# A change to a kernel

A Trainium2 kernel in raw Bass. Each change is traced through the code before it is run; then its result is given, and at the end why.

## The inputs

From the reference program:

~~~python
kernel_name = 'mk_adj_ffn_d4_adj_256_16a8cf'
~~~

The reference program's inputs, by name, type and shape:

~~~text
x: float32 [2708, 256]
adj: float32 [2708, 2708]
L0_gnn_W: float32 [256, 512]
L0_ffn_router_w: float32 [32, 256]
L0_ffn_router_b: float32 [32]
L0_ffn_W1: float32 [32, 256, 64]
L0_ffn_b1: float32 [32, 64]
L0_ffn_W2: float32 [32, 64, 256]
L0_ffn_b2: float32 [32, 256]
L1_gnn_W1: float32 [256, 256]
L1_gnn_b1: float32 [256]
L1_gnn_W2: float32 [256, 256]
L1_gnn_b2: float32 [256]
L1_gnn_W3: float32 [256, 256]
L1_gnn_b3: float32 [256]
L1_gnn_g1: float32 [256]
L1_gnn_be1: float32 [256]
L1_gnn_g2: float32 [256]
L1_gnn_be2: float32 [256]
L1_gnn_g3: float32 [256]
L1_gnn_be3: float32 [256]
L1_ffn_gate_w: float32 [256, 8]
L1_ffn_gate_b: float32 [8]
L1_ffn_W1: float32 [8, 256, 512]
L1_ffn_b1: float32 [8, 512]
L1_ffn_W2: float32 [8, 512, 256]
L1_ffn_b2: float32 [8, 256]
L2_gnn_W_proj: float32 [256, 256]
L2_gnn_b_proj: float32 [256]
L2_gnn_W_gcn: float32 [256, 256]
L2_gnn_b_gcn: float32 [256]
L2_ffn_Wg: float32 [256, 8]
L2_ffn_bg: float32 [8]
L2_ffn_bias: float32 [8]
L2_ffn_W1: float32 [8, 256, 512]
L2_ffn_b1: float32 [8, 512]
L2_ffn_W2: float32 [8, 512, 256]
L2_ffn_b2: float32 [8, 256]
L3_gnn_Wm: float32 [256, 256]
L3_gnn_al: float32 [64]
L3_gnn_ar: float32 [64]
L3_ffn_sW1: float32 [256, 256]
L3_ffn_sb1: float32 [256]
L3_ffn_sW2: float32 [256, 128]
L3_ffn_sb2: float32 [128]
L3_ffn_sW3: float32 [128, 256]
L3_ffn_sb3: float32 [256]
L3_ffn_eW1: float32 [4, 256, 128]
L3_ffn_eb1: float32 [4, 128]
L3_ffn_eW2: float32 [4, 128, 64]
L3_ffn_eb2: float32 [4, 64]
L3_ffn_eW3: float32 [4, 64, 256]
L3_ffn_eb3: float32 [4, 256]
L3_ffn_gW: float32 [256, 4]
L3_ffn_gb: float32 [4]
~~~

## The kernel

This version passes the check below. Parts that the changes do not touch are left out, as marked.

~~~python
from contextlib import ExitStack
import numpy as np
import concourse.bass as bass
from concourse import mybir
F32 = mybir.dt.float32
F16 = mybir.dt.float16
ALU = mybir.AluOpType
ACT = mybir.ActivationFunctionType
AX = mybir.AxisListType
N = 2708
D = 256
P = 128
# ... lines 13 to 16 left out
CW = 452
NC = CH * CW
# ... lines 19 to 46 left out
_ROWS = {}
_at = 0
for _name, _n in (("router_b", E0), ("L1_b1", D), ("L1_b2", D), ("L1_b3", D), ("gate_b", E1), ("bg", E1),
                  ("bias", E1), ("gb", E3), ("sb3", D)):
    _ROWS[_name] = (_at, _n)
    _at += _n
NROWS = _at
# ... lines 54 to 61 left out
def build(nc, io):
    ctx = ExitStack()
    with ctx:
        def sb(name, shape, dt=F32):
            return ctx.enter_context(nc.sbuf_tensor(name, shape, dt))
        def sem(name):
# ... lines 68 to 70 left out
        XX = sb("XX", [P, KT * D])
# ... lines 72 to 77 left out
        XH = XX[:, 0:NP].bitcast(F16).rearrange("p (f n) -> p f n", f=FT)
        XL = XX[:, NP:2 * NP].bitcast(F16).rearrange("p (f n) -> p f n", f=FT)
        HAh = R2[:, 0:KT * HS // 2].bitcast(F16).rearrange("p (k d) -> p k d", d=HS)
        HAl = R2[:, KT * HS // 2:KT * (HS + D) // 2].bitcast(F16).rearrange("p (k d) -> p k d", d=D)
        HBh = XX[:, 0:KT * P].bitcast(F16).rearrange("p (k d) -> p k d", d=D)
        HBl = XX[:, KT * P:KT * D].bitcast(F16).rearrange("p (k d) -> p k d", d=D)
# ... lines 84 to 89 left out
        yg2 = BIG[:, YG:YG + 2048].rearrange("p (u a n) -> p u a n", u=4, a=2)
        gbe = BIG[:, YG:YG + 1536].rearrange("p (l w n) -> p l w n", l=3, w=2)
        etmp = BIG[:, YG + 1536:YG + 2048].rearrange("p (u n) -> p u n", u=2)
# ... lines 93 to 99 stand in the diff
        many_f = sb("many_f", [P, 4])
        cnt = sb("cnt", [P, KT])
        bits = sb("bits", [P, 4, 1], U32)
        room = sb("room", [P, 2, 1])
# ... lines 104 to 113 stand in the diff
        lt = sb("lt", [P, P], F16)
        one2 = sb("one2", [P, P], F16)
        ident16 = sb("ident16", [P, P], F16)
# ... lines 117 to 123 stand in the diff
        lane16 = sb("lane16", [P, P], F16)
        tile16 = sb("tile16", [P, JMAX], F16)
        pos1 = sb("pos1", [P, 1])
        which = sb("which", [P, 2 * KT], F16)
# ... lines 128 to 151 left out
        ps = ctx.enter_context(nc.psum_tensor("ps", [P, 8, 512], F32))
# ... lines 153 to 170 left out
        diag = XX[:, 0:14 * P].rearrange("p (q c) -> p q c", c=P)
# ... lines 172 to 195 left out
        class Stage:
            def __init__(self, kind, **totals):
                self.kind, self.base = kind, {}
                for n, total in totals.items():
                    key = (kind, n)
                    if key not in sems:
                        sems[key], counts[key] = sem(f"{kind}_{n}"), 0
# ... lines 203 to 214 left out
        class Own:
            def __init__(self, name):
                self.sem, self.n = sem(name), 0
            def inc(self, op):
                op.then_inc(self.sem, 1)
                self.n += 1
                return self.n
        dv, ac, po = Own("dve_own"), Own("act_own"), Own("pool_own")
# ... lines 223 to 229 left out
            return pe.matmul(out, al, bh, start=False, stop=stop)
        LC = Stage("const", ld=0, v=0, p=0, id=0, x0=0, x1=0, x2=0, x3=0)
        small = [(cols[:, :], "cols"), (rowsf[:, :], "rows"), (b2f[:, :], "b2"), (sel2[:, :], "sel2"),
# ... lines 233 to 239 stand in the diff
            for c, (a, b) in enumerate(XCH):
                sp.dma_start(xT[:, :, 2 * a * P:2 * b * P], io["xT"][:, :, 2 * a * P:2 * b * P]).then_inc(LC[f"x{c}"], 16)
                if c == 0:
# ... lines 243 to 249 stand in the diff
            pool.iota(itmp[:, 256:257], [[1, 1]], base=1, channel_multiplier=1).then_inc(LC["p"], 1)
        def const_first(v):
            v.memset(eps[:, :], LN_EPS).then_inc(LC["v"], 1)
            v.memset(mhalf[:, :], -0.5).then_inc(LC["v"], 1)
            v.memset(HAh[:, :, D:D + 1], 1.0).then_inc(LC["v"], 1)
            v.memset(onesf[:, :], 1.0).then_inc(LC["v"], 1)
# ... lines 256 to 262 stand in the diff
            v.tensor_copy(which[:, :], itmp[:, 0:2 * KT]).then_inc(LC["v"], 1)
# ... lines 264 to 276 stand in the diff
            def __init__(self, src, hi, lo, n, width):
                self.src, self.hi, self.lo, self.n, self.width = src, hi, lo, n, width
                self.base, self.other = wblocks[0], others[0] // 4
                wblocks[0] += n
# ... lines 281 to 283 left out
            def sp(self, sp):
                for b in range(self.n):
# ... lines 286 to 288 left out
                    sp.dma_start(wstage[:, m % 4, 0:self.width], self.src[:, self.at(b)]).then_inc(WS[f"ld{m % 4}"], 16)
            def act(self, act, first=0, last=None):
                for b in range(first, self.n if last is None else last):
                    m = self.base + b
                    act.wait_ge(WS[f"ld{m % 4}"], 16 * (m // 4 - self.other) + 16)
                    act.activation(self.hi[:, self.at(b)], wstage[:, m % 4, 0:self.width], ACT.Copy).then_inc(WS["hi"], 1)
            def pool(self, pool):
                for b in range(self.n):
                    m = self.base + b
                    pool.wait_ge(WS["hi"], m + 1)
                    pool.tensor_tensor(self.lo[:, self.at(b)], wstage[:, m % 4, 0:self.width], self.hi[:, self.at(b)],
                                       ALU.subtract).then_inc(WS["lo"], 1)
        def fsplit(n):
            return BIG[:, 0:n // 2].bitcast(F16), BIG[:, n // 2:n].bitcast(F16)
        class FromMemory:
            def __init__(self, i, hi, lo, n):
                self.i, self.parts, self.n, self.done = i, (hi, lo), n, []
            def sp(self, sp, sem):
                for c in range(4):
                    at = slice(c * self.n // 4, (c + 1) * self.n // 4)
                    for h in range(2):
                        sp.dma_start(self.parts[h][:, at], later[self.i - 1, h, :, at]).then_inc(sem, 16)
# ... lines 311 to 314 left out
        class LaterWeights:
# ... lines 316 to 319 left out
            raw = XX[:, 0:6 * ST].rearrange("p (u n) -> p u n", u=6)
            cut = XX[:, 6 * ST:10 * ST].bitcast(F16).rearrange("p (u h n) -> p u h n", u=4, h=2)
# ... lines 322 to 328 left out
            def raw_weights(self, b):
                return io["f2"][:, self.at(b)] if b < self.N else io["f3"][:, self.at(b - self.N)]
# ... lines 331 to 335 left out
            def load(self, sp, s, g):
                for b in (2 * g, 2 * g + 1):
                    if b >= 6:
                        sp.wait_ge(WS["lo"], self.base + b - 5)
                    sp.dma_start(self.raw[:, b % 6, :], io["f1"][:, self.at(b)]).then_inc(s[self.LD[b % 6]], 16)
# ... lines 341 to 345 left out
            def high(self, act, s, g):
                for b in (2 * g, 2 * g + 1):
                    s.wait(act, self.LD[b % 6], 16 * (b // 6) + 16)
                    s.wait(act, f"w{b % 4}", 16 * (b // 4))
                    act.activation(self.cut[:, b % 4, 0, :], self.raw[:, b % 6, :], ACT.Copy).then_inc(WS["hi"], 1)
            def low(self, pool):
                for b in range(self.N):
                    m = self.base + b
                    pool.wait_ge(WS["hi"], m + 1)
                    pool.tensor_tensor(self.cut[:, b % 4, 1, :], self.raw[:, b % 6, :], self.cut[:, b % 4, 0, :], ALU.subtract)\
# ... lines 356 to 368 left out
        def root_act(act, q, n, s):
            k = ac.inc(act.activation(nrt[:, 5, q:q + n], mvt[:, q:q + n, 1], ACT.Ln, bias=eps[:, 0:1]))
            act.wait_ge(ac.sem, k)
            act.activation(nrt[:, 0, q:q + n], nrt[:, 5, q:q + n], ACT.Exp, scale=-0.5).then_inc(s["le"], 1)
        def root_pool(pool, q, n, s):
            k = po.inc(pool.tensor_scalar(nrt[:, 5, q:q + n], mvt[:, q:q + n, 1], LN_EPS, None, ALU.add))
            pool.wait_ge(po.sem, k)
            pool.tensor_tensor(nrt[:, 0, q:q + n], nrt[:, 5, q:q + n], mhalf[:, 0:n], ALU.pow).then_inc(s["le"], 1)
        def newton(v, q, n, last=True):
            r = nrt[:, 0, q:q + n]
            k = dv.inc(v.scalar_tensor_tensor(nrt[:, 1, q:q + n], mvt[:, q:q + n, 1], LN_EPS, r, ALU.add, ALU.mult))
            v.wait_ge(dv.sem, k)
            k = dv.inc(v.scalar_tensor_tensor(nrt[:, 2, q:q + n], nrt[:, 1, q:q + n], -0.5, r, ALU.mult, ALU.mult))
            v.wait_ge(dv.sem, k)
# ... lines 383 to 385 left out
            v.wait_ge(dv.sem, dv.inc(op))
# ... lines 387 to 390 left out
        def wait_all(v):
            v.wait_ge(dv.sem, dv.n)
# ... lines 393 to 397 left out
        def low_half(v, s, j, b):
            s.wait(v, "xh", j + 1)
            v.tensor_tensor(xtp[:, j % 2, 1, :, :], ps[:, b, :].rearrange("p (q c) -> p q c", q=4), xtp[:, j % 2, 0, :, :],
                            ALU.subtract).then_inc(s["xl"], 1)
        def aggregates(v, s, i, k):
            v.wait_ge(dv.sem, k)
# ... lines 404 to 427 left out
        class S0:
# ... lines 429 to 432 left out
            def pe(self, pe):
                s = self.st
                w = [z[:, 0:4 * D].rearrange("p (s f d) -> p f s d", s=2, f=FT) for z in (WH, WLo)]
                pe.wait_ge(LC["id"], 16)
                def turn_in(j):
                    for c, (a, b) in enumerate(XCH):
                        if j == a:
                            pe.wait_ge(LC[f"x{c}"], 16)
# ... lines 441 to 467 left out
            def act(self, act, beside):
                s = self.st
                act.preload_act_table_set("natural_log_exp_and_others")
                act.wait_ge(LC["v"], 3)
                def rows_in(i):
                    s.wait(act, "tx", i + 1)
                    act.activation(x[:, pair(i), :], bank2(2 + i % 2), ACT.Copy).then_inc(s["xe"], 1)
                rows_in(0)
                for i in range(PR + 4):
# ... lines 477 to 479 left out
                    if 0 <= j < PR:
                        s.wait(act, "mm", j + 1)
                        b = 4 + 2 * (j % 2)
                        act.activation(HAh[:, pair(j), 0:D], ps[:, b:b + 2, D:2 * D], ACT.Copy).then_inc(s["hh"], 1)
# ... lines 484 to 497 left out
            def dve(self, v, beside):
                s = self.st
                const_first(v)
                for i in range(PR + 5):
                    k = None
                    j = i - 5
                    if 0 <= j < PR:
# ... lines 505 to 507 left out
                        v.tensor_tensor(HAl[:, pair(j), :], ps[:, b:b + 2, D:2 * D], HAh[:, pair(j), 0:D], ALU.subtract)\
# ... lines 509 to 521 left out
        class C0:
# ... lines 523 to 537 left out
            def pe(self, pe, beside):
                s = self.st
                after(pe, self.experts, W[1])
                a0, n0 = _ROWS["L1_b1"]
                def linear(j):
                    s.wait(pe, "xl", j + 1)
                    s.wait(pe, "hl", j - 1)
                    for a in range(2):
                        out = ps[:, 4 + j % 2, a * D:(a + 1) * D]
# ... lines 547 to 554 stand in the diff
                        linear(i - 3)
                    if 0 <= i - 1 < PR:
                        turns(pe, s, i - 1, 2 + (i - 1) % 2)
                    if i >= 6:
                        beside.early(pe, i - 6)
            def act(self, act):
                s = self.st
                for i in range(PR + 4):
                    j = i - 4
                    if 0 <= j < PR:
                        s.wait(act, "mm", j + 1)
                        act.activation(nrow[:, pair(j), :], bank2(4 + j % 2), ACT.Copy).then_inc(s["nn"], 1)
# ... lines 567 to 578 left out
            def dve(self, v):
# ... lines 580 to 591 left out
                for i in range(PR + 5):
                    j = i - 5
                    if 0 <= j < PR:
                        s.wait(v, "hh", j + 1)
                        for a in range(2):
                            t = 2 * j + a
                            op = v.scalar_tensor_tensor(HAl[:, t, :], ps[:, 4 + j % 2, a * D:(a + 1) * D], dinv[:, t:t + 1],
                                                        HAh[:, t, 0:D], ALU.mult, ALU.subtract)
# ... lines 600 to 618 left out
        def take_two(v, s, i):
            for t in (2 * i, 2 * i + 1):
                v.wait_ge(s[f"d{t % 4}"], s.at(f"d{t % 4}") + 16 * (t // 4) + 16)
                m = LAST if t == KT - 1 else P
                k = dv.inc(v.scalar_tensor_tensor(x[0:m, t, :], yg2[0:m, t % 4, 0, :], sm[0:m, 0, t, :], x[0:m, t, :],
                                                  ALU.mult, ALU.add))
            v.wait_ge(dv.sem, k)
# ... lines 626 to 630 left out
        class C1:
            GR = -(-PR // 2)
# ... lines 633 to 686 left out
            def act(self, act, filter):
# ... lines 688 to 690 left out
                for i in range(PR + 9):
                    j = i - 8
                    if 0 <= j < PR:
                        s.wait(act, "mm", j + 1)
                        act.activation(HAh[:, pair(j), 0:D], bank2(6 + j % 2), ACT.Copy).then_inc(s["hh"], 1)
# ... lines 696 to 704 left out
                    if 0 <= j < PR and (j % 2 == 1 or j == PR - 1):
# ... lines 706 to 715 left out
                        act.activation(self.h2[:, g % 2, 0, :, 0:n, :], self.th[:, :, 0:n * P].rearrange("p m (t c) -> p m t c", c=P),
                                       ACT.Copy).then_inc(s["h2h"], 1)
# ... lines 718 to 723 left out
            def dve(self, v, filter):
                s = self.st
                after(v, *self.before)
                for i in range(PR + 10):
# ... lines 728 to 751 left out
                    if 0 <= j < PR and (j % 2 == 1 or j == PR - 1):
# ... lines 753 to 755 left out
                        v.tensor_tensor(self.h2[:, g % 2, 1, :, 0:n, :], self.th[:, :, 0:n * P].rearrange("p m (t c) -> p m t c", c=P),
                                        self.h2[:, g % 2, 0, :, 0:n, :], ALU.subtract).then_inc(s["h2l"], 1)
                    if i == PR + 2:
                        filter.square(v, 0)
        class C2:
# ... lines 761 to 817 left out
            def columns(self, dst, j):
                return dst[:, :, 2 * j * P:2 * (j + 1) * P].rearrange("p f (a c) -> p a f c", a=2)
            def tile(self, b):
                return ps[:, b, :].rearrange("p (a f c) -> p a f c", a=2, f=FT)
            def act(self, act):
                s = self.st
                after(act, self.experts)
                for i in range(PR + 4):
                    j = i - 4
                    if 0 <= j < PR:
                        s.wait(act, "mm", j + 1)
                        act.activation(x[:, pair(j), :], bank2(4 + j % 2), ACT.Copy).then_inc(s["hh"], 1)
                    k = {6: (0,), 7: (1, 2), 8: (3,), 9: (4, 5), 10: (6,), 11: (7,)}.get(i, ())
                    for z in k:
                        c, h = self.SPREAD[z]
                        s.wait(act, "fm", z + 1)
                        act.activation(GAT.first(h)[:, c * CW:(c + 1) * CW], ps[:, 7, 0:CW], ACT.Copy, scale=-0.8)\
                           .then_inc(s["nn"], 1)
                    j = i - 2
                    if 0 <= j < PR:
                        s.wait(act, "tx", j + 1)
                        act.activation(self.columns(xT, j), self.tile(j % 2), ACT.Copy).then_inc(s["xe"], 1)
                        s.wait(act, "t", j + 1)
                        act.activation(self.columns(XH, j), self.tile(2 + j % 2), ACT.Copy).then_inc(s["xh"], 1)
# ... lines 842 to 846 left out
            def dve(self, v):
                s = self.st
                after(v, self.experts)
                for i in range(PR + 3):
# ... lines 851 to 853 left out
                    if 0 <= j < PR:
                        s.wait(v, "xh", j + 1)
                        v.tensor_tensor(self.columns(XL, j), self.tile(2 + j % 2), self.columns(XH, j), ALU.subtract)\
# ... lines 857 to 871 left out
        class Rows:
# ... lines 873 to 891 left out
                             start=f == 0, stop=f == FT - 1)
                mm.then_inc(s["lg"], 1)
            def bias(self, pe, s):
# ... lines 895 to 902 stand in the diff
                dv.inc(v.tensor_copy(gbias[:, 0:self.E], ps[:, 7, PR * self.E:(PR + 1) * self.E]))
            def high(self, act, s, t, turned):
                s.wait(act, "rs", t + 1)
# ... lines 906 to 911 left out
                act.activation(row[:, t % 3, 0:D], yln[:, t % 4, :], ACT.Copy).then_inc(s["rh"], 1)
            def low(self, v, s, t):
                s.wait(v, "rh", t + 1)
                v.tensor_tensor(row[:, t % 3, D:2 * D], yln[:, t % 4, :], row[:, t % 3, 0:D], ALU.subtract).then_inc(s["rl"], 1)
            def away(self, act, s, t, turned):
                s.wait(act, "t", turned + t + 1)
                s.wait(act, "lg", t - 3)
                act.activation(xt[:, t % 4, :, :].rearrange("p q c -> p (q c)"), ps[:, 2 + t % 2, 0:D].bitcast(F16), ACT.Copy)\
                   .then_inc(s["xv"], 1)
                act.dma_start(xrows[t * P:(t + 1) * P, :], row[:, t % 3, :]).then_inc(s[f"sr{t % 3}"], 16)
        def statistics(v, s, t, q):
            k = stats(v, x[:, t, :], q)
            v.wait_ge(dv.sem, k)
# ... lines 925 to 929 left out
        class P0:
            def __init__(self, flow):
                self.rows = Rows(E0, 4 * D, ["router_b"])
                self.st = Stage("seq", **{f"d{4 + u}": 16 * len(range(u, KT, 3)) for u in range(3)},
                                **{f"w{u}": 16 * len(range(u, KT, 4)) for u in range(4)},
                                hi=KT, lo=KT, used=KT, ev=KT, ag=KT, le=KT, t=KT, zp=1, **Rows.totals())
# ... lines 936 to 938 left out
                self.freed = [self.st.end(n) for n in ("used", "w0", "w1", "w2", "w3")]
            def pool(self, pool):
                zero_tail(pool, self.st)
            def load(self, sp, t):
                s = self.st
                dst = aslot(4 + t % 3)
                cols = min(P, NC - t * P)
                src = io["adjT"].rearrange("(k p) i -> p k i", p=P)[:, :, t * P:t * P + cols]
                sp.dma_start(dst[:, :, 0:cols], src).then_inc(s[f"d{4 + t % 3}"], 16)
# ... lines 948 to 954 left out
            def pe(self, pe):
                s, rows = self.st, self.rows
                for t in range(KT):
# ... lines 958 to 971 left out
                    mm.then_inc(s["used"], 1)
# ... lines 973 to 975 left out
            def early_high(self, act, t, h):
                self.st.wait(act, f"d{4 + t % 3}", 16 * (t // 3) + 16)
                ks = slice(h * KT // 2, (h + 1) * KT // 2)
                op = act.activation(pslot(t % 4)[:, 0, ks], aslot(4 + t % 3)[:, ks], ACT.Copy)
# ... lines 980 to 988 left out
            def act(self, act):
                s, rows = self.st, self.rows
                def split(t):
# ... lines 992 to 994 left out
                    if t >= 4:
                        s.wait(act, "used", t - 3)
                        s.wait(act, f"w{t % 4}", 16 * (t // 4))
                    act.activation(pslot(t % 4)[:, 0], aslot(4 + t % 3), ACT.Copy).then_inc(s["hi"], 1)
# ... lines 999 to 1007 left out
            def dve(self, v):
                s, rows = self.st, self.rows
                def split(t):
                    s.wait(v, "hi", t + 1)
                    v.tensor_tensor(pslot(t % 4)[:, 1], aslot(4 + t % 3), pslot(t % 4)[:, 0], ALU.subtract).then_inc(s["lo"], 1)
                def take(t):
                    acc = ps[:, t % 2, :]
                    s.wait(v, "used", t + 1)
                    v.tensor_copy(degs[:, t:t + 1], acc[:, D:D + 1])
                    k = dv.inc(v.tensor_scalar(rdt[:, 0, t % 4:t % 4 + 1], acc[:, D:D + 1], 1.0, None, ALU.add))
                    v.wait_ge(dv.sem, k)
                    k = dv.inc(v.reciprocal(rdt[:, 1, t % 4:t % 4 + 1], rdt[:, 0, t % 4:t % 4 + 1]))
                    v.wait_ge(dv.sem, k)
# ... lines 1021 to 1037 left out
        class P1:
            def __init__(self, flow, free, kept):
                self.rows = Rows(E1, 6 * D, ["gate_b"])
                T3 = 3 * KT
                self.st = Stage("seq", **{f"d{u}": 16 * T3 // 6 for u in range(6)}, d6=16 * KT, cb=KT,
                                used=T3, e1=T3, ev=T3, ag=T3 + KT, le=T3 + KT, ny=2 * KT, xh=2 * KT, xl=2 * KT, sq=2 * KT, mm=2 * KT,
                                hh=2 * KT, hl=2 * KT, t=T3, **LATER.totals(), dg=14, gm=4, gb=4, **Rows.totals())
# ... lines 1045 to 1048 left out
                self.freed = [self.st.end(n) for n in ("used", "rl", "cb", "w0", "w1", "w2", "w3")]
                self.counted = [self.st.end("cb")]
            def sp(self, sp):
                s = self.st
                after(sp, self.free, self.kept)
                for n in range(3 * KT + 3):
                    if n < 6:
                        self.flow.st.wait(sp, "ta", (2, 4, 6, 8, 9, 10)[n])
                    s.wait(sp, "used", n - 5)
# ... lines 1058 to 1064 left out
                    if n == 2 or n % 3 == 2 and n > 5:
                        c = max(n - 5, 0) // 3
                        s.wait(sp, "cb", c)
                        sp.dma_start(BIG[:, 6 * SLOT:7 * SLOT], io["adj"][c * P:(c + 1) * P, :]).then_inc(s["d6"], 16)
            def early(self, pe, j):
# ... lines 1070 to 1074 left out
                for n in range(2):
                    for k in (2 * j, 2 * j + 1):
                        mm = three(pe, ps[:, n, :], pslot(n), k, h, l, D, k == 0, k == KT - 1)
                    if j == PR - 1:
                        mm.then_inc(s["used"], 1)
            def pe(self, pe):
# ... lines 1081 to 1098 left out
                def linear(m):
                    s.wait(pe, "sq", m + 1)
                    s.wait(pe, "hl", m - 1)
                    out = ps[:, 4 + m % 2, 0:D]
                    for f in range(FT):
# ... lines 1104 to 1111 stand in the diff
                for n in range(2, T3):
                    p, t = n // KT, n % KT
                    s.wait(pe, f"d{n % 6}", 16 * (n // 6) + 16)
# ... lines 1115 to 1143 left out
                    mm.then_inc(s["used"], 1)
# ... lines 1145 to 1147 left out
            def act(self, act):
                s, rows = self.st, self.rows
                def raw(m):
                    s.wait(act, "used", m + 1)
# ... lines 1152 to 1158 left out
                def high(m):
                    s.wait(act, "ny", m + 1)
                    s.wait(act, "t", m - 2)
                    act.activation(row[:, m % 3, 0:D], nrow[:, m % KT, :], ACT.Copy).then_inc(s["xh"], 1)
                def turned(m):
                    s.wait(act, "t", m + 1)
                    s.wait(act, "mm", m - 3)
                    act.activation(xt[:, m % 4, :, :].rearrange("p q c -> p (q c)"), ps[:, 2 + m % 2, 0:D].bitcast(F16), ACT.Copy)\
                       .then_inc(s["sq"], 1)
                for i in range(3):
# ... lines 1169 to 1175 stand in the diff
                    if m % KT and m > 2:
                        right(m - 1)
                    s.wait(act, "ag", m + 1)
# ... lines 1179 to 1202 left out
            def dve(self, v):
# ... lines 1204 to 1206 left out
                for c in [n for two in names for n in two] + ["b_gcn"]:
                    for f in range(FT):
                        a = _COLS[c] + f
# ... lines 1210 to 1216 stand in the diff
                    v.tensor_tensor(nrow[:, t, :], nrow[:, t, :], etmp[:, m % 2, :], ALU.add).then_inc(s["ev"], 1)
                    s.wait(v, "ev", m + 1)
                def right(m):
                    t, (h, l) = m % KT, self.H[m // KT + 1]
                    s.wait(v, "hh", m + 1)
                    v.scalar_tensor_tensor(l[:, t, :], ps[:, 4 + m % 2, 0:D], dinv[:, t:t + 1], h[:, t, 0:D], ALU.mult, ALU.subtract)\
                     .then_inc(s["hl"], 1)
                def norm(m, q):
                    t, i = m % KT, m // KT
                    k = dv.inc(v.scalar_tensor_tensor(yln[:, t % 4, :], nrow[:, t, :], mvt[:, q, 0:1], gbe[:, i, 0, :],
                                                      ALU.subtract, ALU.mult))
                    v.wait_ge(dv.sem, k)
# ... lines 1229 to 1234 left out
                for m in range(2 * KT):
# ... lines 1236 to 1239 left out
                    v.wait_ge(dv.sem, k)
# ... lines 1241 to 1244 left out
                    v.wait_ge(dv.sem, dv.inc(newton(v, q, 1, last=False)))
# ... lines 1246 to 1248 left out
                    v.tensor_tensor(row[:, m % 3, D:2 * D], nrow[:, t, :], row[:, m % 3, 0:D], ALU.subtract).then_inc(s["xl"], 1)
# ... lines 1250 to 1255 left out
                for t in range(KT + 1):
                    m, q = 2 * KT + t, 4 + t % 4
                    if t < KT:
                        add(m)
                        k = stats(v, nrow[:, t, :], q)
                        v.wait_ge(dv.sem, k)
# ... lines 1262 to 1265 left out
                    if t < KT:
                        s.wait(v, "le", 2 * KT + 2 * t + 1)
                        v.wait_ge(dv.sem, dv.inc(newton(v, q, 1, last=False)))
                        v.wait_ge(dv.sem, dv.inc(norm(m, q)))
                        v.wait_ge(dv.sem, dv.inc(v.tensor_tensor(x[:, t, :], x[:, t, :], nrow[:, t, :], ALU.add)))
# ... lines 1271 to 1277 left out
        class P2:
            def __init__(self, flow, free, top):
                self.rows = Rows(E1, 4 * D, ["bg", "bias"])
                self.st = Stage("seq", **{f"d{4 + u}": 16 * len(range(u, KT, 3)) for u in range(3)}, r=KT, nn=KT, zp=1,
                                hi=KT, lo=KT, used=KT, ev=KT, ag=KT, le=KT, t=KT, **Rows.totals())
# ... lines 1283 to 1285 left out
                self.freed = [self.st.end("used")]
            def sp(self, sp):
# ... lines 1288 to 1297 left out
                with sp.Else():
                    loads(io["adjT"])
            def pe(self, pe):
                s, rows = self.st, self.rows
                for t in range(KT):
# ... lines 1303 to 1306 left out
                    for k in range(KT):
                        if t == 0 and k % 2 == 0:
                            self.flow.st.wait(pe, "hl", k // 2 + 1)
                        if t == 3 and k == 2:
                            rows.bias(pe, s)
                        if t >= 3 and k == 6:
                            rows.turn(pe, s, t - 3, 0)
# ... lines 1314 to 1321 stand in the diff
            def pool(self, pool):
                s = self.st
                for t in range(KT + 1):
                    if t >= 1:
# ... lines 1326 to 1333 left out
            def first_part(self, act, t):
                s = self.st
                s.wait(act, "nn", t + 1)
                s.wait(act, "used", t - 3)
                act.activation(pslot(t % 4)[:, 0], aslot(4 + t % 3), ACT.Copy).then_inc(s["hi"], 1)
# ... lines 1339 to 1358 left out
            def dve(self, v):
                s, rows = self.st, self.rows
                def split(t):
                    s.wait(v, "hi", t + 1)
                    v.tensor_tensor(pslot(t % 4)[:, 1], aslot(4 + t % 3), pslot(t % 4)[:, 0], ALU.subtract).then_inc(s["lo"], 1)
# ... lines 1364 to 1368 left out
                for t in range(KT + 2):
                    if 1 <= t <= KT:
                        s.wait(v, "used", t)
# ... lines 1372 to 1386 left out
        class Route:
# ... lines 1388 to 1399 left out
            def sp(self, sp):
# ... lines 1401 to 1406 left out
                if self.A == 1:
                    sp.dma_start(selE, io["selE"]).then_inc(self.st["sel"], 16)
                else:
                    b2 = io["b2"][0:self.E, self.i * D:(self.i + 1) * D].rearrange("(o e) d -> o e d", o=1)
                    sp.dma_start(b2rows.rearrange("p (e d) -> p e d", d=D), b2.to_broadcast([P, self.E, D])).then_inc(self.st["sel"], 16)
# ... lines 1412 to 1460 left out
            def dve(self, v):
                s, E, A, J = self.st, self.E, self.A, self.J
                shape = [P, KT, E]
                def link(op):
                    v.wait_ge(dv.sem, dv.inc(op))
# ... lines 1466 to 1582 left out
        class Degrees:
# ... lines 1584 to 1586 left out
            def pool(self, pool):
                self.st.wait(pool, "d", 1)
                pool.tensor_tensor(dinv[:, :], degs[:, :], mhalf[:, 0:1].to_broadcast([P, KT]), ALU.pow).then_inc(self.st["r"], 1)
            def dve(self, v):
# ... lines 1591 to 1594 left out
                v.wait_ge(dv.sem, dv.inc(v.tensor_tensor(dtmp[:, 0, :], degs[:, :], dinv[:, :], ALU.mult)))
                k = dv.inc(v.scalar_tensor_tensor(dtmp[:, 1, :], dtmp[:, 0, :], -0.5, dinv[:, :], ALU.mult, ALU.mult))
                v.wait_ge(dv.sem, k)
                v.scalar_tensor_tensor(dinv[:, :], dtmp[:, 1, :], 1.5, dinv[:, :], ALU.add, ALU.mult).then_inc(s["ok"], 1)
        class Many:
# ... lines 1600 to 1611 left out
            def answer(self, v):
                s = self.st
                s.wait(v, "ar", 1)
                v.wait_ge(dv.sem, dv.inc(v.tensor_scalar(many_f[:, 2:3], many_f[:, 1:2], float(TOPK_ROWS), None, ALU.is_gt)))
                v.tensor_copy(many[:, :], many_f[0:1, 2:3]).then_inc(s["ok"], 1)
        def with_bias(v, s, e, out, both, done):
            k = dv.inc(v.tensor_tensor(out, both[:, 0:D], b2rows[:, dyn(e * D, D)], ALU.add))
            v.wait_ge(dv.sem, k)
# ... lines 1620 to 1627 left out
        class Experts0:
# ... lines 1629 to 1703 left out
            def act(self, act):
# ... lines 1705 to 1712 left out
                def hidden(j):
# ... lines 1714 to 1721 left out
                    act.activation(hh[:, u, 0:1, :], hact[:, u, 0:1, :], ACT.Copy).then_inc(s["hi"], 1)
# ... lines 1723 to 1732 left out
            def dve(self, v):
                s, J = self.st, self.J
                def low(j):
                    u = j % 2
                    s.wait(v, "hi", j + 1)
                    v.tensor_tensor(hl[:, u, 0:1, :], hact[:, u, 0:1, :], hh[:, u, 0:1, :], ALU.subtract).then_inc(s["lo"], 1)
# ... lines 1739 to 1748 left out
        class Experts:
# ... lines 1750 to 1779 left out
            def weights_high(self, act, b):
# ... lines 1781 to 1783 left out
                act.activation(LATER.cut[:, b % 4, 0, :], LATER.raw[:, b % 4, :], ACT.Copy).then_inc(s["rh"], 1)
# ... lines 1785 to 1863 left out
            def act(self, act):
# ... lines 1865 to 1872 left out
                def hidden(q):
# ... lines 1874 to 1883 left out
                    act.activation(hh2[:, u, :, :], hact2[:, u, :, :], ACT.Copy).then_inc(s["hi"], 1)
# ... lines 1885 to 1894 left out
            def dve(self, v, between=None):
# ... lines 1896 to 1899 left out
                def low(q):
                    u = q % 2
                    s.wait(v, "hi", q + 1)
                    v.tensor_tensor(hl2[:, u, :, :], hact2[:, u, :, :], hh2[:, u, :, :], ALU.subtract).then_inc(s["lo"], 1)
# ... lines 1904 to 1919 left out
        class TopRows:
# ... lines 1921 to 1930 left out
            def sp(self, sp):
                s = self.st
                with self.branch(sp):
                    with sp.Fori(0, KT) as t:
                        sp.dma_start(self.A, io["adj"][dyn(t * P, P), :]).then_inc(s["ld"], 16)
# ... lines 1936 to 1957 left out
            def dve(self, v):
# ... lines 1959 to 1962 left out
                with self.branch(v), v.Fori(0, KT) as t:
# ... lines 1964 to 1970 left out
                    v.wait_ge(s["ld"], 16 * t + 16)
# ... lines 1972 to 2008 left out
        class GAT:
# ... lines 2010 to 2023 left out
            scored = sem("scored")
# ... lines 2025 to 2034 left out
            def early_sp(self, sp, route):
                after(sp, route)
                sp.dma_start(R2[:, 0:512].rearrange("p (i d) -> p i d", i=2), io["al"]).then_inc(self.st["al"], 16)
            def scores(self, v):
# ... lines 2039 to 2062 left out
                for f in range(FT):
                    k = dv.inc(v.tensor_copy(self.reph[:, f, :, :], every[:, f, 0].to_broadcast(wide)))
                    v.wait_ge(dv.sem, k)
# ... lines 2066 to 2080 left out
            def steps(self, eng, x, body, after_step={}, first={}, near_end=None):
                n0 = KT * x
# ... lines 2083 to 2099 left out
            def pe(self, pe, near_end):
# ... lines 2101 to 2111 left out
                for x in range(3):
                    def body(n, k, u, turn):
# ... lines 2114 to 2130 left out
                        mm.then_inc(s["used"], 1)
                    self.steps(pe, x, body, first={1: turn_scores}, near_end=near_end)
            def release(self, act, x):
                s = self.st
                act.wait_ge(s["used"], KT * (x + 1))
# ... lines 2136 to 2139 left out
                for p in range(2):
                    act.activation(self.NUM[:, p, :].rearrange("p (c n) -> p c n", c=2), ps[:, 2 * p:2 * p + 2, 0:CW],
                                   ACT.Copy).then_inc(s["ev"], 1)
# ... lines 2143 to 2148 left out
            def spread(self, act, x, heads=range(HEADS)):
                s = self.st
                act.wait_ge(s["nt"], 2 * x + 2)
                for h in heads:
                    src, dst = self.halves(h)
                    for d in dst:
                        act.activation(self.IB[d, h // 2, :], self.INV[src], ACT.Copy).then_inc(s["sp"], 1)
            def act(self, act):
# ... lines 2157 to 2173 left out
                def body(n, k, u, turn):
                    if not (isinstance(n, int) and n < 2):
                        act.wait_ge(s["used"], n - 1)
# ... lines 2177 to 2179 left out
                    act.activation(self.G[:, u, 4 * HF:].rearrange("p (h c) -> p h c", h=HEADS),
                                   zp[:, dyn(HEADS * k, HEADS)].rearrange("p (h o) -> p h o", o=1).to_broadcast([P, HEADS, 32]),
                                   ACT.Copy).then_inc(s["gg"], 1)
# ... lines 2183 to 2185 left out
            def pool(self, pool):
# ... lines 2187 to 2189 left out
                def spread(x):
                    cols = slice(x * THIRD, (x + 1) * THIRD)
                    for i, tile in enumerate(self.Qb(x)):
                        q = q_dram[2 * i:2 * i + 2, cols].rearrange("(o h) n -> o h n", o=1)
                        pool.dma_start(tile, q.to_broadcast([P, 2, THIRD])).then_inc(s[f"q{x}"], 16)
# ... lines 2195 to 2200 left out
                pool.wait_ge(s["used"], 3 * KT)
                for z in (cwh, cwl):
                    pool.memset(z, 0.0).then_inc(s["pad"], 1)
            def take(self, v, x):
                s = self.st
                v.wait_ge(s["used"], KT * (x + 1))
                v.tensor_scalar(self.DEN.rearrange("p (c n) -> p c n", c=2), ps[:, 4:6, 0:CW], 1e-37, None, ALU.max)\
                 .then_inc(s["den"], 1)
            def refine(self, v, x):
# ... lines 2210 to 2213 left out
                v.scalar_tensor_tensor(self.INV, self.DEN, 2.0, self.INV, ALU.subtract, ALU.mult).then_inc(s["nt"], 1)
# ... lines 2215 to 2237 left out
            def dve(self, v):
# ... lines 2239 to 2263 left out
                link(v.tensor_tensor(er3, er3, M, ALU.subtract))
# ... lines 2265 to 2270 left out
                def body(n, k, u, turn, x):
                    v.wait_ge(s[f"a{u}"], turn * 16 + 16)
                    if not (isinstance(n, int) and n < 2):
                        v.wait_ge(s["used"], n - 1)
# ... lines 2275 to 2291 left out
        class Tail:
            GT = CW // 4
            GR = 8
# ... lines 2295 to 2308 left out
            def __init__(self, gat):
                self.ln = Stage("seq", mean=CH, d=CH, sq=CH, var=CH, sd=2 * CH, rs=CH, nt=2 * CH, y=CH, hi=CH, lo=CH, d4=32)
                self.gate = Stage("seq", lg=CH, t=CH, xv=3, cw=3, fm=3, a=12, tr=CH, rh=CH, rl=CH, gb=1, gm=1)
# ... lines 2312 to 2316 left out
            def sp(self, sp):
                n, s, out = self.ln, self.st, sem("out_done")
# ... lines 2319 to 2321 left out
                for c in range(CH):
                    s.wait(sp, "ev", c + 1)
                    sp.dma_start(io["out"][:, :, chunk(c)], xT[:, :, chunk(c)]).then_inc(out, 16)
# ... lines 2325 to 2331 left out
            def mean(self, pe, c):
# ... lines 2333 to 2337 left out
                    n.wait(pe, "d", c)
                    g.wait(pe, "rl", c // 2 * 2)
                for f in range(FT):
                    mm = pe.matmul(ps[:, self.spots(c)[0], 0:CW], meanf, xT[:, f, chunk(c)], start=f == 0, stop=f == FT - 1)
# ... lines 2342 to 2349 stand in the diff
            def var(self, pe, c):
                n = self.ln
                n.wait(pe, "sq", c + 1)
                if c > 1:
# ... lines 2354 to 2360 left out
            def pe(self, pe):
# ... lines 2362 to 2419 left out
                for c in range(CH):
# ... lines 2421 to 2436 left out
                    mm.then_inc(s["bc"], 1)
                    s.wait(pe, "ev", c)
                    for f in range(FT):
# ... lines 2440 to 2447 stand in the diff
                        first_layer(c + 1)
                    s.wait(pe, "lo", c * 9 + 9)
                    for f in range(FT):
# ... lines 2451 to 2453 left out
            def act(self, act):
# ... lines 2455 to 2467 left out
                def high(c):
                    n.wait(act, "y", c + 1)
                    act.activation(XH[:, :, chunk(c)], self.d_[:, c % 2, :, :], ACT.Copy).then_inc(n["hi"], 1)
# ... lines 2471 to 2475 left out
                def gate_high(x):
                    act.wait_ge(self.gat.st["pad"], 3)
                    for c in (2 * x, 2 * x + 1):
                        g.wait(act, "tr", c + 1)
                        act.activation(cwh[0:self.E, chunk(c)], ps[0:self.E, 5 - c % 2, 0:CW], ACT.Copy).then_inc(g["rh"], 1)
# ... lines 2481 to 2486 left out
                act.activation(self.gbias, ps[0:self.E, 6, CW:CW + 1], ACT.Copy).then_inc(g["gb"], 1)
# ... lines 2488 to 2494 left out
                g.wait(act, "gb", 1)
                spread = [(0, 7), (0, 8), (1, 0), (1, 1)]
                for c in range(CH):
                    even, more = c % 2 == 0, c // 2 + 1 < CH // 2
                    for i in range(9):
# ... lines 2500 to 2511 left out
                        act.activation(self.hi[:, i, :], src, ACT.Copy).then_inc(s["hi"], 1)
# ... lines 2513 to 2538 left out
            def dve(self, v):
                n, g, s, gat, E, GT, GR = self.ln, self.gate, self.st, self.gat, self.E, self.GT, self.GR
                shape = [GT, GR, E]
                def link(op):
                    v.wait_ge(dv.sem, dv.inc(op))
# ... lines 2544 to 2551 left out
                def scale(c):
# ... lines 2553 to 2557 left out
                    v.scalar_tensor_tensor(self.sd_[:, u, :], self.r2_[:, u, :], 3.0, self.sd_[:, u, :],
                                           ALU.subtract, ALU.mult).then_inc(n["nt"], 1)
# ... lines 2560 to 2563 left out
                def low(c):
                    n.wait(v, "hi", c + 1)
                    v.tensor_tensor(XL[:, :, chunk(c)], self.d_[:, c % 2, :, :], XH[:, :, chunk(c)], ALU.subtract).then_inc(n["lo"], 1)
                def gates(x):
# ... lines 2568 to 2582 left out
                    v.tensor_tensor(M, L, bc(m1), ALU.subtract).then_inc(g["a"], 1)
# ... lines 2584 to 2590 left out
                    v.tensor_tensor(ex, m2, m1, ALU.subtract).then_inc(g["a"], 1)
# ... lines 2592 to 2598 left out
                def gate_low(x):
                    for c in (2 * x, 2 * x + 1):
                        g.wait(v, "rh", c + 1)
                        v.tensor_tensor(cwl[0:E, chunk(c)], ps[0:E, 5 - c % 2, 0:CW], cwh[0:E, chunk(c)], ALU.subtract).then_inc(g["rl"], 1)
# ... lines 2603 to 2615 left out
                for c in range(CH):
                    even, more = c % 2 == 0, c // 2 + 1 < CH // 2
                    for i in range(9):
# ... lines 2619 to 2625 left out
                        v.tensor_tensor(self.lo[:, i, :], src, self.hi[:, i, :], ALU.subtract).then_inc(s["lo"], 1)
# ... lines 2627 to 2786 left out
    for n, E, H in ((0, E0, H0), (1, E1, H1), (2, E1, H1)):
# ... lines 2788 to 2827 left out
def kernel(**inputs):
# ... lines 2829 to 2832 left out
    io = {k[3:]: nc.dram_tensor(k, v.shape, mybir.dt.from_np(v.dtype), kind="ExternalInput").ap()
          for k, v in arrays.items()}
    io["out"] = nc.dram_tensor("out_xT", (P, FT, NC), F32, kind="ExternalOutput").ap()
# ... lines 2836 to 2839 left out
~~~

## The check

Each version is built for the chip and then run in the instruction-level simulator with its race detector on. The run must end, and the outputs must be finite and agree with the reference within bounds. A version can fail by a data race, a semaphore race, a deadlock, NaN or inf, wrong values, a read of memory that it has not written, or a refusal by the build. The simulator fills memory that was never written with NaN and refuses most reads of bytes that still belong to an earlier tile.

## Change 1, to the kernel above

~~~diff
--- before.py
+++ after.py
@@ -93,7 +93,7 @@
         gv = BIG[:, YG + 512:YG + 512 + 5 * KT * HEADS].rearrange("p (i n) -> p i n", i=5)
         selE = BIG[:, 16384:16384 + E0 * P // 2].bitcast(F16)
         b2rows = BIG[:, 16384:16384 + E1 * D]
-        rowsf = XX[0:1, 0:NROWS]
+        rowsf = XX[0:2, 0:NROWS]
         b2f = XX[:, NROWS:NROWS + 4 * D]
         itmp = XX[:, NROWS + 4 * D:NROWS + 4 * D + 512].bitcast(I32)
         many = sb("many", [1, 1], I32)
@@ -104,10 +104,11 @@
         WH = sb("WH", [P, WL], F16)
         WLo = sb("WLo", [P, WL], F16)
         cols = sb("cols", [P, NCOLS])
-        rowh = sb("rowh", [1, NROWS], F16)
-        rowl = sb("rowl", [1, NROWS], F16)
-        bgh = sb("bgh", [1, D], F16)
-        bgl = sb("bgl", [1, D], F16)
+        rowp = sb("rowp", [2, NROWS], F16)
+        rowl = XX[0:2, NROWS:NROWS + NROWS // 2].bitcast(F16)
+        bgp = sb("bgp", [2, D], F16)
+        bgl = sb("bgl", [2, D], F16)
+        pick = sb("pick", [2, 2])
         b2h = sb("b2h", [P, 4, D], F16)
         b2l = sb("b2l", [P, 4, D], F16)
         sel2 = sb("sel2", [P, 2 * P], F16)
@@ -117,7 +118,7 @@
         iota = sb("iota", [1, JMAX])
         ident = sb("ident", [P, P])
         onesf = sb("onesf", [P, P])
-        ones16 = sb("ones16", [1, 512], F16)
+        ones16 = sb("ones16", [2, 512], F16)
         rev = sb("rev", [P, E0])
         eps = sb("eps", [P, 1])
         mhalf = sb("mhalf", [P, 2])
@@ -233,7 +234,7 @@
                  (lt[:, :], "lt"), (one2[:, :], "one2"), (ident16[:, :], "ident16"),
                  (iota[:, :], "iota"), (rev[:, :], "rev"), (ones16[:, :], "ones16")]
         XCH = [(0, 3), (3, 6), (6, 9), (9, 11)]
-        CONST_DVE = 17
+        CONST_DVE = 21
         LC.done = [(LC["ld"], 16 * len(small)), (LC["v"], CONST_DVE)]
         def first_loads(sp):
             sp.dma_start(ident[:, :], io["ident"]).then_inc(LC["id"], 16)
@@ -243,7 +244,8 @@
                     W[0].sp(sp)
         def const_loads(sp):
             for dst, name in small:
-                sp.dma_start(dst, io[name]).then_inc(LC["ld"], 16)
+                src = io[name].to_broadcast([2, io[name].shape[1]]) if name in ("rows", "ones16") else io[name]
+                sp.dma_start(dst, src).then_inc(LC["ld"], 16)
         def const_pool(pool):
             pool.iota(itmp[:, 0:P], [[1, P]], base=0, channel_multiplier=0).then_inc(LC["p"], 1)
             pool.iota(itmp[:, 128:128 + JMAX], [[P, JMAX]], base=DUMP + 1, channel_multiplier=1).then_inc(LC["p"], 1)
@@ -256,7 +258,7 @@
         def const_dve(v):
             v.wait_ge(LC["ld"], 16 * len(small))
             v.wait_ge(LC["p"], 3)
-            v.tensor_copy(rowh[:, :], rowsf[:, :]).then_inc(LC["v"], 1)
+            v.tensor_copy(rowp[:, :], rowsf[:, :]).then_inc(LC["v"], 1)
             v.tensor_copy(b2h[:, :, :].rearrange("p a b -> p (a b)"), b2f[:, :]).then_inc(LC["v"], 1)
             v.tensor_copy(lane16[:, :], itmp[:, 0:P]).then_inc(LC["v"], 1)
             v.tensor_copy(tile16[:, :], itmp[:, 0:JMAX]).then_inc(LC["v"], 1)
@@ -264,13 +266,19 @@
             v.tensor_copy(dump[:, :], itmp[:, 128:128 + JMAX]).then_inc(LC["v"], 1)
             v.tensor_copy(pos1[:, :], itmp[:, 256:257]).then_inc(LC["v"], 1)
             v.wait_ge(LC["v"], 11)
-            v.tensor_tensor(rowl[:, :], rowsf[:, :], rowh[:, :], ALU.subtract).then_inc(LC["v"], 1)
+            v.tensor_tensor(rowl, rowsf[:, :], rowp[:, :], ALU.subtract).then_inc(LC["v"], 1)
             v.tensor_tensor(b2l[:, :, :].rearrange("p a b -> p (a b)"), b2f[:, :],
                             b2h[:, :, :].rearrange("p a b -> p (a b)"), ALU.subtract).then_inc(LC["v"], 1)
             v.tensor_scalar(padm[:, :], pos1[:, :], float(LAST), None, ALU.is_le).then_inc(LC["v"], 1)
             v.tensor_scalar(padbig[:, :], pos1[:, :], float(LAST), 16384.0, ALU.is_gt, ALU.mult).then_inc(LC["v"], 1)
             v.memset(cnt[:, :], 0.0).then_inc(LC["v"], 1)
             v.memset(dtmp[:, :, :], 0.0).then_inc(LC["v"], 1)
+            v.tensor_scalar(pick[:, 0:1], pos1[0:2, :], -1.0, 2.0, ALU.mult, ALU.add).then_inc(LC["v"], 1)
+            v.tensor_scalar(pick[:, 1:2], pos1[0:2, :], 1.0, None, ALU.subtract).then_inc(LC["v"], 1)
+            v.wait_ge(LC["v"], CONST_DVE - 2)
+            v.tensor_scalar(rowl, rowl, pick[:, 1:2], None, ALU.mult).then_inc(LC["v"], 1)
+            v.wait_ge(LC["v"], CONST_DVE - 1)
+            v.scalar_tensor_tensor(rowp[:, :], rowp[:, :], pick[:, 0:1], rowl, ALU.mult, ALU.add).then_inc(LC["v"], 1)
         WS = Stage("w", ld0=0, ld1=0, ld2=0, ld3=0, hi=0, lo=0)
         wblocks, others = [0], [0]
         class Weights:
@@ -547,8 +555,7 @@
                         for f in range(FT):
                             mm3(pe, out, xtp[:, j % 2, 0, 2 * a + f, :], xtp[:, j % 2, 1, 2 * a + f, :],
                                 WH[:, f * D:(f + 1) * D], WLo[:, f * D:(f + 1) * D], start=f == 0)
-                        pe.matmul(out, ones16[:, 0:P], rowh[:, a0:a0 + n0], start=False, stop=False)
-                        mm = pe.matmul(out, ones16[:, 0:P], rowl[:, a0:a0 + n0], start=False, stop=True)
+                        mm = pe.matmul(out, ones16[:, 0:P], rowp[:, a0:a0 + n0], start=False, stop=True)
                     mm.then_inc(s["mm"], 1)
                 for i in range(PR + 3):
                     if 0 <= i - 3 < PR:
@@ -895,8 +902,7 @@
                 for i, r in enumerate(self.rows):
                     a, n = _ROWS[r]
                     out = ps[:, 7, PR * n:(PR + 1) * n]
-                    pe.matmul(out, ones16[:, 0:P], rowh[:, a:a + n], start=i == 0, stop=False)
-                    mm = pe.matmul(out, ones16[:, 0:P], rowl[:, a:a + n], start=False, stop=i == len(self.rows) - 1)
+                    mm = pe.matmul(out, ones16[:, 0:P], rowp[:, a:a + n], start=i == 0, stop=i == len(self.rows) - 1)
                 mm.then_inc(s["pz"], 1)
             def bias_out(self, v, s):
                 s.wait(v, "pz", 1)
@@ -1104,8 +1110,7 @@
                         w = 2 * D * (m // KT + 1) + f * D
                         mm3(pe, out, xt[:, m % 4, f, :], xt[:, m % 4, 2 + f, :], WH[:, w:w + D], WLo[:, w:w + D], start=f == 0)
                     a, n = _ROWS[f"L1_b{m // KT + 2}"]
-                    pe.matmul(out, ones16[:, 0:P], rowh[:, a:a + n], start=False, stop=False)
-                    pe.matmul(out, ones16[:, 0:P], rowl[:, a:a + n], start=False, stop=True).then_inc(s["mm"], 1)
+                    pe.matmul(out, ones16[:, 0:P], rowp[:, a:a + n], start=False, stop=True).then_inc(s["mm"], 1)
                 for j in range(self.flow.BESIDE, PR):
                     self.early(pe, j)
                 vectors()
@@ -1169,7 +1174,7 @@
                     s.wait(act, "gm", i + 1)
                     act.activation(gbe[:, i, :, :].rearrange("p w n -> p (w n)"), ps[:, 5 + i, :], ACT.Copy).then_inc(s["gb"], 1)
                 s.wait(act, "gm", 4)
-                act.activation(bgh[:, :], ps[0:1, 4, 0:D], ACT.Copy).then_inc(s["gb"], 1)
+                act.activation(bgp[:, :], ps[0:2, 4, 0:D], ACT.Copy).then_inc(s["gb"], 1)
                 for n in range(1, 2 * KT + 1):
                     m = n - 1
                     raw(m)
@@ -1210,7 +1215,9 @@
                         v.tensor_scalar(diag[:, q, :], ident[:, :], cols[:, a:a + 1], None, ALU.mult).then_inc(s["dg"], 1)
                         q += 1
                 s.wait(v, "gb", 4)
-                dv.inc(v.tensor_tensor(bgl[:, :], ps[0:1, 4, 0:D], bgh[:, :], ALU.subtract))
+                v.wait_ge(dv.sem, dv.inc(v.tensor_tensor(bgl[:, :], ps[0:2, 4, 0:D], bgp[:, :], ALU.subtract)))
+                v.wait_ge(dv.sem, dv.inc(v.tensor_scalar(bgl[:, :], bgl[:, :], pick[:, 1:2], None, ALU.mult)))
+                dv.inc(v.scalar_tensor_tensor(bgp[:, :], bgp[:, :], pick[:, 0:1], bgl[:, :], ALU.mult, ALU.add))
                 def add(m):
                     t = m % KT
                     s.wait(v, "e1", m + 1)
@@ -1314,8 +1321,7 @@
                         if t >= 3 and k == 14:
                             rows.logits(pe, s, t - 3)
                         three(pe, out, pr, k, HAh, HAl, D, k == 0, False)
-                    pe.matmul(out[:, 0:D], ones16[:, 0:P], bgh[:, :], start=False, stop=False)
-                    pe.matmul(out[:, 0:D], ones16[:, 0:P], bgl[:, :], start=False, stop=True).then_inc(s["used"], 1)
+                    pe.matmul(out[:, 0:D], ones16[:, 0:P], bgp[:, :], start=False, stop=True).then_inc(s["used"], 1)
                 for t in range(KT - 3, KT):
                     rows.turn(pe, s, t, 0)
                     rows.logits(pe, s, t)
@@ -2342,8 +2348,7 @@
                 mm.then_inc(n["mean"], 1)
             def means(self, pe):
                 a, w = _ROWS["gb"]
-                pe.matmul(ps[0:self.E, 6, CW:CW + 1], rowh[:, a:a + w], ones16[:, 0:1], start=True, stop=False)
-                pe.matmul(ps[0:self.E, 6, CW:CW + 1], rowl[:, a:a + w], ones16[:, 0:1], start=False, stop=True)\
+                pe.matmul(ps[0:self.E, 6, CW:CW + 1], rowp[:, a:a + w], ones16[:, 0:1], start=True, stop=True)\
                   .then_inc(self.gate["gm"], 1)
                 for c in range(2):
                     self.mean(pe, c)
@@ -2440,8 +2445,7 @@
                         out, fs = ps[:, 6 + f, 0:CW], slice(f * P, (f + 1) * P)
                         mm3(pe, out, b2h[:, 3, fs], b2l[:, 3, fs], cwh[:, chunk(c)], cwl[:, chunk(c)], start=True)
                         a = _ROWS["sb3"][0] + f * P
-                        pe.matmul(out, rowh[:, a:a + P], ones16[:, 0:CW], start=False, stop=False)
-                        pe.matmul(out, rowl[:, a:a + P], ones16[:, 0:CW], start=False, stop=False)
+                        pe.matmul(out, rowp[:, a:a + P], ones16[:, 0:CW], start=False, stop=False)
                     if even and more:
                         mean(c + 2)
                     if c + 1 < CH:
~~~

### Trace

1. The diff, in order.
   - `rowsf` grows from `XX[0:1, 0:NROWS]` to `XX[0:2, 0:NROWS]`.
   - `rowh`, `bgh` and the old `rowl` go. `rowp` [2, NROWS], `bgp`, `bgl` [2, D] and `pick` [2, 2] are allocated. `rowl` becomes a view, `XX[0:2, NROWS:NROWS + NROWS // 2].bitcast(F16)`.
   - `ones16` becomes [2, 512].
   - `CONST_DVE` goes from 17 to 21.
   - `const_loads` broadcasts "rows" and "ones16" to two partitions.
   - `const_dve` copies into `rowp`, writes `rowl` in `XX`, and gains four operations on `pick`, `rowl` and `rowp` with two waits on `LC["v"]`.
   - `C0.pe`, `Rows.bias`, `P1.linear`, `P2.pe`, `Tail.means` and the sb3 product each replace a pair of K=1 matmuls by one K=2 matmul.
   - `P1.act` and `P1.dve` build `bgp` from `ps[0:2, 4, 0:D]` and merge it through `pick`.

2. Semaphore counts. `const_first` gives 4 increments of `LC["v"]`: `eps`, `mhalf`, `HAh`, `onesf`. Before `v.wait_ge(LC["v"], 11)` there are 7 copies: `rowp`, `b2h`, `lane16`, `tile16`, `which`, `dump`, `pos1`. That makes 11. Then `rowl`, `b2l`, `padm`, `padbig`, `cnt`, `dtmp` reach 17, and the two `pick` columns reach 19 = `CONST_DVE - 2`. The scaling of `rowl` makes 20 and the merge 21. Each wait is reachable, and each needs every increment so far, so the totals agree with the constant and neither wait hangs.

3. Arithmetic of the merge. `pos1` comes from an iota with base 1 and channel multiplier 1, so partitions 0 and 1 hold 1 and 2. `pick[:, 0:1]` is -pos+2 = 1, 0; `pick[:, 1:2]` is pos-1 = 0, 1. `rowp` ends as the high half on partition 0 and the low half on partition 1. With `ones16` equal to one on both, the K=2 product is high plus low, the same sum as the two old products. The scaled `rowl` is in place at equal offsets and dtype, and the following wait on 20 orders it before the merge. The values intended are right.

4. Broadcast loads. Is a [1, n] DRAM row broadcast to [2, n] legal? A DMA source may repeat, by the Trainium skill's DMA page, and the destinations are distinct. `ones16` and `rowsf` on partition 1 are thus written by the loads that `v.wait_ge(LC["ld"], 16 * len(small))` waits for. That question closes there.

5. Where does the new `rowl` lie? Its columns are NROWS to NROWS + NROWS // 2 of `XX`, partitions 0 and 1. The line beneath `rowsf` reads `b2f = XX[:, NROWS:NROWS + 4 * D]`, also starting at column NROWS, on all 128 partitions. `_ROWS` sums four rows of D = 256 (`L1_b1`, `L1_b2`, `L1_b3`, `sb3`) plus the E0, E1 and E3 rows, so NROWS exceeds 1024 and `rowl` covers more than 512 float32 columns. `b2f` has 1024. The ranges therefore share at least the first 512 columns of `b2f` on partitions 0 and 1. `itmp` begins 1024 columns past NROWS; a small-E row count keeps `rowl` short of it.

6. Are the `b2f` reads finished before `rowl` is written? The first reader is `v.tensor_copy(b2h[...], b2f[:, :])`, which is among the 11 increments waited for, so that read precedes the write. The load of `b2f` is covered by `LC["ld"]`. The second reader is different. The order is:
   `v.tensor_tensor(rowl, rowsf[:, :], rowp[:, :], ALU.subtract).then_inc(LC["v"], 1)`
   `v.tensor_tensor(b2l[...], b2f[:, :], b2h[...], ALU.subtract).then_inc(LC["v"], 1)`
   The first now writes, as fp16, bytes that the second reads as float32. In the old code `rowl` was a separate tensor, so no wait was needed here.

7. Does anything order those two on the Vector engine? The next wait after the 11 is on `CONST_DVE - 2`, six instructions after `b2l`. Nothing stands between. The Trainium skill's VectorE page says that the drain between operations does not make a same-engine read-after-write safe, and measures stale reads without a semaphore. The kernel's own habit agrees: `newton`, `norm` and `link` wait on `dv.sem` between dependent operations. So write and read of `XX[0:2, NROWS:...]` are unordered: a race on every schedule, since no wait or drain stands between these two instructions.

8. The values if the write does land first: `b2l` on partitions 0 and 1 becomes two packed fp16 residuals read as one float32, minus `b2h`. That replaces the low part of b2 by a wrong number in its leading columns, which is finite or not according to the bit patterns. It is a second consequence of the same overlap, met later.

9. Remaining places. In `P1.dve`, `bgl` is written, waited on, scaled, waited on, then merged into `bgp`; the write of `bgp` by ScalarE is covered by `s.wait(v, "gb", 4)`. `ps[0:2, 4, 0:D]` reads one more partition of the bank; the lines that fill bank 4 are left out. The merge into `bgp` is an increment on `dv`; the printed `s.wait(pe, "hl", m - 1)` in `P1.pe` waits for later Vector engine increments and so carries it to `P2.pe`, as it did for `bgl`. The matmul operands start at partition 0 with K=2 on both sides. In `Tail.means` the single matmul carries `start=True, stop=True`, and `gm` still rises by 1. The removed matmuls held no waits.

10. Weighing. Counts, merge arithmetic, broadcast loads and K=2 products hold. The overlap of `rowl` with `b2f` is certain, and the unordered write and read on the Vector engine come at the start of the kernel, before any wrong value could reach an output. The forecast is that the race detector reports a data race between the `rowl` subtraction and the `b2l` subtraction.

Verdict before the run: it fails with a data race (chance of passing: 4 in 100).

### Result

The version failed with a data race.

~~~text
RaceCondition: Single-core race (core 0)
READ(XX) without proper synchronization with prior op WRITE(XX) which is DVE instruction #141, but this READ is only synchronized with DVE instructions through #140.
Prior Instruction I-8830 : DVE TensorTensor wait:S[const_v]>=11 out=[dt.float16@XX_set+2168:[[11264, 2], [1, 1084]]] in=[dt.float32@XX_set:[[5632, 2], [1, 1084]], dt.float16@rowp_set:[[1084, 2], [1, 1084]]] op=AluOpType.subtract  update:S[const_v]++1
Current Instruction I-8831 : DVE TensorTensor out=[dt.float16@b2l_set:[[1024, 128], [1, 1024]]] in=[dt.float32@XX_set+1084:[[5632, 128], [1, 1024]], dt.float16@b2h_set:[[1024, 128], [1, 1024]]] op=AluOpType.subtract  update:S[const_v]++1
~~~

## Trying a fix

Step 7, on the overlap of step 5, found this fault: I-8830, DVE instruction #141, writes `rowl` at `XX` offset 2168 in fp16, the byte of offset 1084 in float32 where I-8831 reads `b2f`, synchronized only through #140. The read must finish before the write.

~~~diff
--- before.py
+++ after.py
@@ -267,7 +267,8 @@
             v.tensor_copy(pos1[:, :], itmp[:, 256:257]).then_inc(LC["v"], 1)
             v.wait_ge(LC["v"], 11)
-            v.tensor_tensor(rowl, rowsf[:, :], rowp[:, :], ALU.subtract).then_inc(LC["v"], 1)
             v.tensor_tensor(b2l[:, :, :].rearrange("p a b -> p (a b)"), b2f[:, :],
                             b2h[:, :, :].rearrange("p a b -> p (a b)"), ALU.subtract).then_inc(LC["v"], 1)
+            v.wait_ge(LC["v"], 12)
+            v.tensor_tensor(rowl, rowsf[:, :], rowp[:, :], ALU.subtract).then_inc(LC["v"], 1)
             v.tensor_scalar(padm[:, :], pos1[:, :], float(LAST), None, ALU.is_le).then_inc(LC["v"], 1)
             v.tensor_scalar(padbig[:, :], pos1[:, :], float(LAST), 16384.0, ALU.is_gt, ALU.mult).then_inc(LC["v"], 1)
~~~

The `b2l` subtraction becomes increment 12, so the new wait completes the last printed read of `b2f` before `rowl` overwrites it. The total stays 21, and the waits on 19 and 20 still order the merge. No storage moves. The remaining risk is in left-out lines: whether partition 1 of `ps[0:2, 4, 0:D]` is written, and whether every reader of `rowp` waits for the merge. A pass is likely. Chance of passing: 77 in 100.

The patched version passed the check.

The run confirms that with `b2l` formed first and a wait on 12 before `rowl`, the check passes; the patched version was not run on a chip. It cures the fault: `b2f` is read before its bytes are reused. The change is kept whole, and only the back-to-back issue of the two subtractions is given up. No run tested the new order without the wait, so the wait's own need is not proven.

## Why change 1 failed

A view of a shared buffer may be written only after the last read of what the bytes held before, and here the write stood in front of that read. In the starting kernel `rowl` was a tensor of its own, so the same adjacent pair touched no common bytes and needed neither an order nor a wait.

A chip could be harmed too, though this is not run: the Trainium skill's VectorE page says the drain does not make a same-engine read-after-write safe, and by the code a write that lands first replaces `b2f` values on two partitions.

The trace in hindsight. The forecast was right, by the right cause. Step 5 decided it by setting the `rowl` and `b2f` column ranges side by side, and step 7 by finding no wait between the two instructions. The message gives 542 shared columns, in agreement with step 5's bound of at least 512, and step 5's remark on `itmp` holds, since `rowl` ends at column 1625 and `itmp` starts at 2108.

Step 9 rested on left-out lines for what fills bank 4; the patched version keeps those lines, so the check accepts them, with nothing settled about the chip. Step 8's wrong `b2l` was not seen in a run; in the patched version the ranges still meet, but `b2l` is formed before `rowl` is written.

To carry over. When a change turns a tensor of its own into a view of a shared buffer, lay out the column ranges of every view live at that moment, and check that every read of the old contents is ordered before the view's first write. A wait between the write and a later read of the old contents would order the two, but the read would still get the new bytes.
